# A change to a kernel

A Trainium2 kernel in raw Bass. Each change is traced through the code before it is run; then its result is given, and at the end why.

## The inputs

From the reference program:

~~~python
kernel_name = 'mk_flamingo_gated_d1_seqx_r8_f01f62'
~~~

The reference program's inputs, by name, type and shape:

~~~text
x: float32 [4, 256, 256]
fside_BxS2xS2_0: float32 [4, 256, 256]
ctx_1024: float32 [4, 256, 128]
g_xattn: float32 [1]
g_ffn: float32 [1]
L0_ffn_expert_wealth: float32 [8]
L0_ffn_conf_W: float32 [8, 256]
L0_ffn_conf_b: float32 [8]
L0_ffn_base_gate: float32 [256, 896]
L0_ffn_base_up: float32 [256, 896]
L0_ffn_base_down: float32 [896, 256]
L0_ffn_gate_A: float32 [8, 256, 64]
L0_ffn_gate_B: float32 [8, 64, 896]
L0_ffn_up_A: float32 [8, 256, 64]
L0_ffn_up_B: float32 [8, 64, 896]
L0_ffn_down_A: float32 [8, 896, 64]
L0_ffn_down_B: float32 [8, 64, 256]
~~~

## The kernel

This version passes the check below. Parts that the changes do not touch are left out, as marked.

~~~python
from contextlib import ExitStack
import concourse.bass as bass
from concourse import mybir
ALU = mybir.AluOpType
ACT = mybir.ActivationFunctionType
F32 = mybir.dt.float32
F32R = mybir.dt.float32r
I32 = mybir.dt.int32
U32 = mybir.dt.uint32
BF16 = mybir.dt.bfloat16
AX_X = mybir.AxisListType.X
P = 128
EPS = 1e-6
LN_EPS = 1e-5
QMAX = 127.0
# ... lines 16 to 21 stand in the diff
    def split_product(outs, hi, lo, whi, wlo, first, last):
        n = len(outs)
        for i in range(n):
            m.matmul(outs[i], hi, whi[i], start=first, stop=False, skip_group_check=True)
        for i in range(n):
            m.matmul(outs[i], hi, wlo[i], start=False, stop=False, skip_group_check=True)
        for i in range(n):
            ins = m.matmul(outs[i], lo, whi[i], start=False, stop=last, skip_group_check=True)
        return ins
    return split_product
def build(nc, x, fside, ctxw, g_xattn, g_ffn, wealth, conf_W, conf_b,
          base_gate, base_up, base_down, gate_A, gate_B, up_A, up_B, down_A, down_B, xn, gun, yg, out):
    NB, S, H = x.shape
    I2 = ctxw.shape[2]
    E, _, R = gate_A.shape
    I = base_gate.shape[1]
    ER = E * R
    SCALING = 16.0 / 64.0
    TB = S // P
    NT = NB * TB
    HC, EC, IC = H // P, ER // P, I // P
    IH = I // 2
    K = 2
    NG = K * NT
    PAIRS = NG * P
    G = E // GE
    GR = GE * R
    PT = pair_tiles(PAIRS, G)
    assert yg.shape[0] == PAIRS + PT * P and GR == P and NG * P == 2 * NB * S
    assert PT % 2 == 1
    assert TB == 2 and HC == 2 and I2 == P and ER == 512 and IH <= 512 and fside.shape[1] == S
    stack = ExitStack()
    with stack:
        def sem(name):
            return stack.enter_context(nc.semaphore(name))
        def sb(name, shape, dt=F32, scope=stack):
            return scope.enter_context(nc.sbuf_tensor(name, shape, dt))
        def ps(name, shape, dt=F32, scope=stack):
            return scope.enter_context(nc.psum_tensor(name, shape, dt))
        xs_all = sb("x_resid", [P, NT, H])
        ident = sb("ident", [P, P])
        identb = sb("identb", [P, P], BF16)
        WB_hi = sb("WB_hi", [P, 2, G, I], F32R)
# ... lines 65 to 76 stand in the diff
        mask = sb("mask", [P, PT, GE])
        share = sb("share", [P, K, NT])
        warm = sb("warm", [P, 1])
        gates = sb("gates", [P, 2])
        base_scope = ExitStack()
        Wbase_hi = sb("Wbase_hi", [P, 2, HC, I], F32R, base_scope)
        Wbase_lo = sb("Wbase_lo", [P, 2, HC, I], F32R, base_scope)
        part1 = ExitStack()
        with part1:
            def s1(name, shape, dt=F32):
                return sb(name, shape, dt, part1)
# ... lines 88 to 109 left out
            cW = s1("cW", [E, H])
            cWT_hi = s1("cWT_hi", [P, HC, E], F32R)
            cWT_lo = s1("cWT_lo", [P, HC, E], F32R)
            rows = s1("rows", [P, 2, E])
            gin = s1("gin", [P, 2])
            rounder = s1("rounder", [P, 2])
# ... lines 116 to 146 stand in the diff
            dif = s1("dif", [P, NT])
            quant = ExitStack()
            with quant:
                q1 = sb("q1", [P, NB, 4, H], F32, quant)
                q2 = sb("q2", [P, NB, 4, I2], F32, quant)
                q2T = sb("q2T", [P, 2, 2, S], BF16, quant)
                hq = sb("hq", [P, 2, TB, S], F32, quant)
                rowb = sb("rowb", [P, 2, S], F32, quant)
                q1T = sb("q1T", [P, 2, 2, HC, S], BF16, quant)
            quant = ExitStack()
            with quant:
                x2T_hi = sb("x2T_hi", [P, NB, 4, H], F32R, quant)[:, :, 2:4, :]
                x2T_lo = sb("x2T_lo", [P, NB, HC, S], F32R, quant)
                sb("stage_rest", [P, 8, S], F32, quant)
                brow = sb("brow", [P, 3, I], F32, quant)
# ... lines 162 to 167 stand in the diff
                return sb(name, shape, dt, part2)
            xin = s2("xin", [P, H])
            xT_hi = s2("xT_hi", [P, HC, P], F32R)
            xT_lo = s2("xT_lo", [P, HC, P], F32R)
            xa = s2("xa", [P, 2, GE, R])
            xaT_hi = s2("xaT_hi", [P, 2, P], F32R)
            xaT_lo = s2("xaT_lo", [P, 2, P], F32R)
            Wd_hi = s2("Wd_hi", [P, IC, H + GR], F32R)
            Wd_lo = s2("Wd_lo", [P, IC, H + GR], F32R)
            gb = s2("gb", [P, I])
            hbuf = s2("hbuf", [P, I])
            hT_hi = s2("hT_hi", [P, IC, P], F32R)
            hT_lo = s2("hT_lo", [P, IC, P], F32R)
            zb = s2("zb", [P, GE, R])
# ... lines 182 to 195 left out
        with psum:
            pG = ps("pG", [P, 2, 512], F32, psum)
            pU = ps("pU", [P, 2, 512], F32, psum)
            pT = ps("pT", [P, 2, 512], F32, psum)
            pY = ps("pY", [P, 512], F32, psum)
# ... lines 201 to 227 left out
        s_pickb, s_rank, s_atrow, s_attrib, s_sorted, s_plan = (sem("s_pickb"), sem("s_rank"), sem("s_atrow"), sem("s_attrib"),
# ... lines 229 to 237 left out
        s_Wd = sem("s_Wd")
        s_down, s_zc, s_zT, s_zhi, s_zlo, s_y, s_yc = (sem("s_down"), sem("s_zc"), sem("s_zT"), sem("s_zhi"), sem("s_zlo"),
# ... lines 240 to 246 left out
        def add(moves, hi, lo, width):
            chunks.append((moves, hi, lo, width))
        def add_rows(source, hi, lo):
            for i in range(2):
                cols = slice(i * IH, (i + 1) * IH)
                add([(view(len(chunks))[:, 0:IH], source[:, cols])], hi[:, cols], lo[:, cols], IH)
        for gu, w in enumerate((base_gate, base_up)):
            for c in range(HC):
                add_rows(w[c * P:(c + 1) * P, :], Wbase_hi[:, gu, c, :], Wbase_lo[:, gu, c, :])
        for c in range(HC):
            for gu, w in enumerate((gate_A, up_A)):
                add([(view(len(chunks)).rearrange("p (e r) -> p e r", e=E), w[:, c * P:(c + 1) * P, :].rearrange("e h r -> h e r"))],
                    WA_hi[:, c, gu].rearrange("p g r -> p (g r)"), WA_lo[:, c, gu].rearrange("p g r -> p (g r)"), ER)
        CH_A = len(chunks)
        for gu, w in enumerate((gate_B, up_B)):
            for g in range(G):
                add_rows(w[GE * g:GE * (g + 1)].rearrange("e r i -> (e r) i"), WB_hi[:, gu, g, :], WB_lo[:, gu, g, :])
# ... lines 264 to 270 stand in the diff
                WdB_hi[:, g:g + 2, :].rearrange("p g h -> p (g h)"), WdB_lo[:, g:g + 2, :].rearrange("p g h -> p (g h)"), 2 * H)
        CH_1 = len(chunks)
        for c0 in range(0, IC, 2):
            c1 = min(c0 + 2, IC)
            w = (c1 - c0) * H
            add([(view(len(chunks))[:, 0:w].rearrange("p (c h) -> p c h", h=H),
                  base_down[c0 * P:c1 * P, :].rearrange("(c p) h -> p c h", p=P))],
                Wd_hi[:, c0:c1, 0:H], Wd_lo[:, c0:c1, 0:H], w)
# ... lines 279 to 284 left out
            g0 = (k * NT + TB * b) * P
            return yg[g0:g0 + TB * P, :].rearrange("(t p) h -> p t h", p=P)
        def unit_of(u):
# ... lines 288 to 293 stand in the diff
            xv = x.rearrange("b (j p) h -> p (b j) h", p=P)
            for b in range(NB):
                sp.dma_start(xs_all[:, 2 * b:2 * b + 2, :], xv[:, 2 * b:2 * b + 2, :]).then_inc(d_x[b], 16)
            for b in range(NB):
                sp.wait_ge(d_x[b], 16)
            for n, (moves, _, _, _) in enumerate(chunks):
                if n >= RING:
                    sp.wait_ge(s_wlo, min(n - RING + 1, CH_1))
                for dst, src in moves:
                    sp.dma_start(dst, src).then_inc(d_raw[n % RING], 16)
# ... lines 304 to 313 left out
        def _(pool):
# ... lines 315 to 331 left out
            g.memset(onesb[:, :], 1.0).then_inc(s_onesb, 1)
            for e in range(E):
                g.memset(tiebreak[:, e:e + 1], float(E - e)).then_inc(s_tiebreak, 1)
# ... lines 335 to 337 left out
            def split_lo(n):
                _, hi, lo, width = chunks[n]
                src = raw[:, n % RING, 0:width]
                if n >= CH_1:
                    src = src.rearrange("p (c h) -> p c h", h=H)
                pool.wait_ge(s_whi, n + 1)
                g.tensor_tensor(lo, src, hi, ALU.subtract).then_inc(s_wlo, 1)
# ... lines 345 to 351 left out
            def rstd_of(b):
                pool.wait_ge(s_var, b + 1)
                vs = mv[:, TB * b:TB * (b + 1), 1]
                g.tensor_scalar(vs, vs, LN_EPS, None, ALU.add).then_inc(s_eps, 1)
                pool.wait_ge(s_eps, b + 1)
                g.tensor_tensor(rstd[:, TB * b:TB * (b + 1)], vs, expo[:, 0:1].to_broadcast([P, TB]), ALU.pow).then_inc(s_rstd, 1)
            def roots(b):
                pool.wait_ge(s_ratio, b + 1)
                g.tensor_tensor(s_rs[:, b], ratio1[:, b, :].unsqueeze(2).to_broadcast([P, HC, 2]), exponents, ALU.pow).then_inc(s_srs, 1)
            def roots2(b):
                pool.wait_ge(s_ratio2, b + 1)
                g.tensor_tensor(s_rs2[:, b, :], ratio2[:, b:b + 1].to_broadcast([P, 2]), expo[:, :], ALU.pow).then_inc(s_srs2, 1)
            def rstd2_of(b):
                pool.wait_ge(s_var2, b + 1)
                vs = mv2[:, TB * b:TB * (b + 1), 1]
                g.tensor_scalar(vs, vs, LN_EPS, None, ALU.add).then_inc(s_eps2, 1)
                pool.wait_ge(s_eps2, b + 1)
                g.tensor_tensor(rstd2[:, TB * b:TB * (b + 1)], vs, expo[:, 0:1].to_broadcast([P, TB]), ALU.pow).then_inc(s_rstd2, 1)
# ... lines 370 to 397 left out
            def gather(j):
                if j:
                    pool.wait_ge(s_xT, j)
                g.indirect_dma_start(out=xin[:, :], out_offset=None, in_=xn,
                                     in_offset=bass.IndirectOffsetOnAxis(ap=tok[:, j:j + 1], axis=0)).then_inc(d_xin, 16)
            def gather_base(j):
# ... lines 404 to 406 left out
                g.indirect_dma_start(out=bin_[:, j % 2].rearrange("p a i -> p (a i)"), out_offset=None, in_=gun,
                                     in_offset=bass.IndirectOffsetOnAxis(ap=tok[:, j:j + 1], axis=0)).then_inc(d_bin[j % 2], 16)
# ... lines 409 to 430 left out
            for b in range(0, NB, 2):
# ... lines 432 to 434 left out
                g.tensor_tensor(xs_all[:, bt, :], xs_all[:, bt, :], yr[:, 1, bt, :], ALU.add).then_inc(s_sum[b], 1)
        @block.scalar
        def _(act):
# ... lines 438 to 440 left out
            a.dma_start(gin[:, 0:1], g_xattn.rearrange("(a e) -> a e", a=1).to_broadcast([P, 1])).then_inc(d_gates, 16)
            a.dma_start(gin[:, 1:2], g_ffn.rearrange("(a e) -> a e", a=1).to_broadcast([P, 1])).then_inc(d_gates, 16)
            for b in range(NB):
                a.dma_start(q1[:, b, 2:4, :], wv[:, b]).then_inc(d_w[b], 16)
            def split(count, end=CH_1):
                for _ in range(count):
# ... lines 447 to 450 left out
                    src = raw[:, n % RING, 0:width]
                    if n >= CH_1:
                        src = src.rearrange("p (c h) -> p c h", h=H)
                    act.wait_ge(d_raw[n % RING], landed[n])
                    a.copy(hi, src).then_inc(s_whi, 1)
# ... lines 456 to 467 left out
            a.dma_start(rows[:, 0, :], conf_b.rearrange("(a e) -> a e", a=1).to_broadcast([P, E])).then_inc(d_small, 16)
            a.dma_start(rows[:, 1, :], wealth.rearrange("(a e) -> a e", a=1).to_broadcast([P, E])).then_inc(d_small, 16)
# ... lines 470 to 482 left out
            def w_row(b):
# ... lines 484 to 486 left out
                a.copy(rowb[:, 0, :], A[4 + b][:, 0:S]).then_inc(s_wrow, 1)
            def c_row(b):
# ... lines 489 to 491 left out
                a.copy(rowb[:, 1, :], A[4 + b][:, 0:S]).then_inc(s_crow, 1)
# ... lines 493 to 506 left out
            def resid(b):
                act.wait_ge(s_x2, TB * (b + 1))
                a.copy(xs_all[:, TB * b:TB * (b + 1), :].rearrange("p t h -> p (t h)"), A[b][:, :]).then_inc(s_resid, 1)
            def x2_hi(b):
                act.wait_ge(s_x2Tp, b + 1)
                a.dma_start(xn[b * S:(b + 1) * S, :].rearrange("(t p) h -> p t h", p=P), q1[:, b, 0:2, :]).then_inc(d_xn, 16)
                a.copy(x2T_hi[:, b].rearrange("p c s -> p (c s)"), A[4 + b][:, :]).then_inc(s_x2hi, 1)
            def unit_out(u):
                t, gu, i = unit_of(u)
# ... lines 516 to 521 left out
                a.copy(brow[:, k % 3, i * IH:(i + 1) * IH], unit_bank(u)[:, 0:IH]).then_inc(s_copied, 1)
                if i == 1:
                    act.wait_ge(s_copied, u + 1)
                    a.dma_start(gun[t * P:(t + 1) * P, gu * I:(gu + 1) * I], brow[:, k % 3, :]).then_inc(d_bn[k % 3], 16)
# ... lines 526 to 611 left out
            def x_hi(j):
                act.wait_ge(s_xT, j + 1)
                if not (isinstance(j, int) and j == 0):
                    act.wait_ge(s_A, j)
                if isinstance(j, int) and j == 1:
                    act.wait_ge(s_direct, 1)
                a.copy(xT_hi[:, :, :].rearrange("p c q -> p (c q)"), pX[:, 0:H]).then_inc(s_xhi, 1)
            def xa_hi(j, first=False):
                act.wait_ge(s_xaT, j + 1)
# ... lines 621 to 636 stand in the diff
            def h_hi(j, first=False):
                act.wait_ge(s_hT, j + 1)
                if not first:
                    act.wait_ge(s_down, j)
                a.copy(hT_hi[:, :, :].rearrange("p c q -> p (c q)"),
                       pT[:, :, :].rearrange("p a q -> p (a q)")[:, 0:I]).then_inc(s_hhi, 1)
            def z_hi(j, first=False):
                act.wait_ge(s_zT, j + 1)
                if not first:
# ... lines 646 to 657 stand in the diff
                if not last:
                    xa_hi(j + 1)
            x_hi(0)
            unit_out(4 * NT - 1)
            xa_hi(0, first=True)
# ... lines 663 to 665 left out
                act.wait_ge(d_bn[i], 16 * len(range(i, 2 * NT, 3)))
            act.wait_ge(s_g, 1)
            a.activation(gb[:, :].rearrange("p (a i) -> p a i", a=2), pG[:, :, 0:IH], ACT.Silu).then_inc(s_silu, 1)
            xa_hi(1)
# ... lines 670 to 676 stand in the diff
            z_hi(PT - 2)
            z_hi(PT - 1)
            for b in range(0, NB, 2):
# ... lines 680 to 684 left out
        def _(dve):
            v = nc.vector
            chains = [0]
            s_chain = sem("s_chain")
            def link(ins):
                ins.then_inc(s_chain, 1)
                chains[0] += 1
                dve.wait_ge(s_chain, chains[0])
# ... lines 693 to 712 left out
            def x_norm(b):
                dve.wait_ge(s_rstd, b + 1)
                for t in range(TB * b, TB * (b + 1)):
                    v.tensor_scalar(q1[:, b, t % TB, :], xs_all[:, t, :], mv[:, t, 0:1], rstd[:, t:t + 1],
                                    ALU.subtract, ALU.mult).then_inc(s_xn, 1)
# ... lines 718 to 727 left out
            def smooth(b):
# ... lines 729 to 731 left out
                for w in range(2):
                    qv = q1[:, b, 2 * w:2 * w + 2, :]
                    v.tensor_tensor(qv, qv, A[b][:, w * H:(w + 1) * H].unsqueeze(1).to_broadcast([P, 2, H]), ALU.mult).then_inc(s_smooth, 1)
# ... lines 735 to 750 left out
            def act_up(b):
                dve.wait_ge(s_sg, b + 1)
                v.tensor_tensor(q2[:, b, 0:2, :], A[4 + b][:, 0:2 * I2].rearrange("p (j q) -> p j q", j=TB), hq[:, b % 2, :, I2:2 * I2], ALU.mult).then_inc(s_a, 1)
            def c_max(b):
                dve.wait_ge(s_cT, b + 1)
                v.tensor_reduce(amx2[:, 1, b:b + 1], A[4 + b][:, 0:S], AX_X, ALU.max, apply_absolute_value=True).then_inc(s_camax, 1)
# ... lines 757 to 759 left out
            def a_max(b):
                dve.wait_ge(s_aT, b + 1)
                link(v.tensor_reduce(amx2[:, 0, b:b + 1], A[b][:, 0:S], AX_X, ALU.max, apply_absolute_value=True))
                v.tensor_scalar(ratio2[:, b:b + 1], amx2[:, 0, b:b + 1], rc2[:, b:b + 1], low2[:, b:b + 1],
                                ALU.mult, ALU.max).then_inc(s_ratio2, 1)
# ... lines 765 to 773 left out
            def x1_rows(b):
# ... lines 775 to 782 left out
                v.tensor_tensor(xv_, xv_, xs_all[:, 2 * b:2 * b + 2, :], ALU.add).then_inc(s_x1, 1)
# ... lines 784 to 790 left out
            def x1_norm(b):
                dve.wait_ge(s_rstd2, b + 1)
                for t in range(TB * b, TB * (b + 1)):
                    v.tensor_scalar(q1[:, b, t % TB, :], A[b][:, t % TB * H:(t % TB + 1) * H], mv2[:, t, 0:1], rstd2[:, t:t + 1],
                                    ALU.subtract, ALU.mult).then_inc(s_x2, 1)
            def x2_lo(b):
                dve.wait_ge(s_x2hi, b + 1)
                v.tensor_tensor(x2T_lo[:, b].rearrange("p c s -> p (c s)"), A[4 + b][:, :],
                                x2T_hi[:, b].rearrange("p c s -> p (c s)"), ALU.subtract).then_inc(s_x2lo, 1)
            def cW_out():
# ... lines 801 to 803 left out
                v.tensor_tensor(cWT_lo[:, :, :], pc, cWT_hi[:, :, :], ALU.subtract).then_inc(s_cWT, 1)
# ... lines 805 to 863 left out
            def row(r):
                return rows[:, r, :].unsqueeze(1).to_broadcast([P, NT, E])
            def per_tile(ap):
                return ap.unsqueeze(2).to_broadcast([P, NT, E])
            dve.wait_ge(s_conf, 1)
            dve.wait_ge(d_small, 32)
            v.tensor_tensor(bids[:, :, :], A[1][:, 0:NT * E].rearrange("p (t e) -> p t e", t=NT), row(0), ALU.add).then_inc(s_logit, 1)
            dve.wait_ge(s_sig, 1)
            dve.wait_ge(s_tiebreak, E)
            tiebreak_b = tiebreak[:, :].unsqueeze(1).to_broadcast([P, NT, E])
            link(v.tensor_tensor(bids[:, :, :], bids[:, :, :], row(1), ALU.mult))
            for k in range(K):
                link(v.tensor_reduce(best[:, k, :], bids[:, :, :], AX_X, ALU.max))
                link(v.tensor_tensor(eq[:, :, :], bids[:, :, :], per_tile(best[:, k, :]), ALU.is_equal))
                link(v.tensor_tensor(eq[:, :, :], eq[:, :, :], tiebreak_b, ALU.mult))
                link(v.tensor_reduce(key[:, :], eq[:, :, :], AX_X, ALU.max))
                link(v.tensor_tensor(pick[:, k], tiebreak_b, per_tile(key[:, :]), ALU.is_equal))
                if k == 0:
                    link(v.scalar_tensor_tensor(out=bids[:, :, :], in0=pick[:, k], scalar=-BIG, in1=bids[:, :, :],
                                                op0=ALU.mult, op1=ALU.add))
# ... lines 884 to 891 stand in the diff
            v.tensor_copy(frow[:, :], irow[:, :])
# ... lines 893 to 929 stand in the diff
            v.tensor_scalar(mask[:, :, 0], sorted_[:, 2, :], -SCALING, SCALING, ALU.mult, ALU.add)
            link(v.scalar_tensor_tensor(out=destf[:, :], in0=sorted_[:, 0, :], scalar=float(P), in1=sorted_[:, 1, :],
                                        op0=ALU.mult, op1=ALU.add))
            link(v.tensor_tensor(sorted_[:, 3, :], sorted_[:, 3, :], fpad[:, :], ALU.mult))
            link(v.tensor_tensor(destf[:, :], destf[:, :], fpad[:, :], ALU.add))
            link(v.tensor_tensor(destf[:, :], destf[:, :], sorted_[:, 3, :], ALU.subtract))
            link(v.tensor_copy(dest[:, :], destf[:, :]))
            v.tensor_scalar(tok[:, :], dest[:, :], NT * P - 1, None, ALU.bitwise_and).then_inc(s_plan, 1)
            dve.wait_ge(s_share, 2)
            v.tensor_scalar(share[:, :, :], share[:, :, :], gates[:, 1:2], None, ALU.mult).then_inc(s_share, 1)
# ... lines 940 to 942 left out
            def x_lo(j):
                dve.wait_ge(s_xhi, j + 1)
                v.tensor_tensor(xT_lo[:, :, :].rearrange("p c q -> p (c q)"), pX[:, 0:H],
                                xT_hi[:, :, :].rearrange("p c q -> p (c q)"), ALU.subtract).then_inc(s_xlo, 1)
            def mask_of(j, a):
                m_ = mask[:, j, :] if isinstance(j, int) else mask[:, bass.ds(j, 1), :].rearrange("p a e -> p (a e)")
                if a == 1:
                    return m_.unsqueeze(2).to_broadcast([P, GE, R])
                return m_.unsqueeze(1).unsqueeze(3).to_broadcast([P, a, GE, R])
            def xa_mask(j, first=False):
                dve.wait_ge(s_A, j + 1)
                if not first:
# ... lines 955 to 966 stand in the diff
                                xaT_hi[:, :, :].rearrange("p a q -> p (a q)"), ALU.subtract).then_inc(s_xalo, 1)
            def halves(ap):
                return ap.rearrange("p (a i) -> p a i", a=2)
            def g_add(j, slot):
                dve.wait_ge(s_g, j + 1)
                dve.wait_ge(d_bin[slot], 8 * j + (0, 8)[slot])
                dve.wait_ge(s_h, j)
                v.tensor_tensor(halves(gb[:, :]), pG[:, :, 0:IH], halves(bin_[:, slot, 0, :]), ALU.add).then_inc(s_gadd, 1)
            def u_add(j, slot):
                dve.wait_ge(s_u, j + 1)
                dve.wait_ge(s_hT, j)
                v.tensor_tensor(halves(hbuf[:, :]), pU[:, :, 0:IH], halves(bin_[:, slot, 1, :]), ALU.add).then_inc(s_uadd, 1)
            def h_mul(j):
                dve.wait_ge(s_silu, j + 1)
                dve.wait_ge(s_uadd, j)
                v.tensor_tensor(hbuf[:, :], hbuf[:, :], gb[:, :], ALU.mult).then_inc(s_h, 1)
            def h_lo(j):
                dve.wait_ge(s_hhi, j + 1)
                v.tensor_tensor(hT_lo[:, :, :].rearrange("p c q -> p (c q)"),
                                pT[:, :, :].rearrange("p a q -> p (a q)")[:, 0:I],
                                hT_hi[:, :, :].rearrange("p c q -> p (c q)"), ALU.subtract).then_inc(s_hlo, 1)
            def z_lo(j):
                dve.wait_ge(s_zhi, j + 1)
                v.tensor_tensor(zT_lo[:, :], pX[:, 0:P], zT_hi[:, :], ALU.subtract).then_inc(s_zlo, 1)
            def y_copy(j, first=False, source=pY[:, 0:H]):
# ... lines 992 to 994 left out
                v.tensor_copy(yb[:, :], source).then_inc(s_yc, 1)
            def tile(j, slot, back2=True, back3=True, last=False):
                if back2:
                    z_lo(j - 2)
                h_lo(j - 1)
                if back2:
                    y_copy(j - 2, not back3)
                g_add(j, slot)
                if not last:
                    x_lo(j + 1)
                u_add(j, slot)
                h_mul(j)
                if not last:
                    xa_mask(j + 1)
                    xa_lo(j + 1)
                z_mask(j - 1, not back2)
            def late_lo(n):
                _, hi, lo, width = chunks[n]
                dve.wait_ge(s_whi, n + 1)
                v.tensor_tensor(lo, raw[:, n % RING, 0:width].rearrange("p (c h) -> p c h", h=H), hi, ALU.subtract).then_inc(s_wlo2, 1)
# ... lines 1015 to 1023 left out
            dve.wait_ge(s_silu, 1)
            v.tensor_tensor(halves(hbuf[:, :]), pU[:, :, 0:IH], halves(gb[:, :]), ALU.mult).then_inc(s_h, 1)
            xa_lo(1)
            for n in range(CH_1, NCH):
# ... lines 1028 to 1041 stand in the diff
            for b in range(NB):
                dve.wait_ge(d_rows[b][0], 16)
                for t in range(TB * b, TB * (b + 1)):
                    v.scalar_tensor_tensor(out=xs_all[:, t, :], in0=yr[:, 0, t, :], scalar=share[:, 0, t:t + 1],
                                           in1=xs_all[:, t, :], op0=ALU.mult, op1=ALU.add).then_inc(s_out1, 1)
                if b % 2:
                    dve.wait_ge(d_rows[b][1], 16)
                    for t in range(TB * b, TB * (b + 1)):
                        dve.wait_ge(s_out1, t + 1)
                        ins = v.scalar_tensor_tensor(out=xs_all[:, t, :], in0=yr[:, 1, t, :], scalar=share[:, 1, t:t + 1],
                                                     in1=xs_all[:, t, :], op0=ALU.mult, op1=ALU.add)
                    ins.then_inc(s_sum[b], 1)
        @block.tensor
        def _(pe):
# ... lines 1056 to 1058 left out
            split_product = products_of(m)
# ... lines 1060 to 1163 left out
            def unit(u):
                t, gu, i = unit_of(u)
# ... lines 1166 to 1172 left out
                for c in range(HC):
                    if t == 0:
                        pe.wait_ge(s_wlo, 2 * (gu * HC + c) + i + 1)
# ... lines 1176 to 1248 left out
            logits(3)
            for u in range(10, 18):
                unit(u)
# ... lines 1252 to 1264 stand in the diff
            pe.wait_ge(s_atrow, 1)
            pe.wait_ge(s_attrib, 1)
            for g in range(NG):
                ins = m.matmul(A[6][:, 0:4 * PT], atrow[:, g, :], attrib[:, g].rearrange("p a j -> p (a j)"),
                               start=(g == 0), stop=(g == NG - 1))
            ins.then_inc(s_sorted, 1)
            for u in range(24, 4 * NT - 1):
# ... lines 1272 to 1279 stand in the diff
                    ins = m.transpose(pX[:, c * P:(c + 1) * P], xin[:, c * P:(c + 1) * P], ident[:, :])
                ins.then_inc(s_xT, 1)
# ... lines 1282 to 1288 stand in the diff
            def xa_T(j):
                pe.wait_ge(s_xac, j + 1)
                for gu in range(2):
                    ins = m.transpose(pX[:, H + gu * P:H + (gu + 1) * P], xa[:, gu].rearrange("p e r -> p (e r)"), ident[:, :])
                ins.then_inc(s_xaT, 1)
            def expand_B(j, gu, halves_, e, first=False):
                if halves_[0] == 0:
                    if gu == 0:
                        pe.wait_ge(s_xalo, j + 1)
                    if first:
                        pe.wait_ge(s_wlo, CH_B)
                    elif isinstance(j, int) and j == 1:
                        pe.wait_ge(s_h, 1)
                    else:
# ... lines 1303 to 1309 stand in the diff
            def h_T(j, first=False):
                pe.wait_ge(s_h, j + 1)
                if not first:
                    pe.wait_ge(s_hlo, j)
                for c in range(IC):
                    ins = m.transpose(pT[:, c // 4, (c % 4) * P:(c % 4 + 1) * P], hbuf[:, c * P:(c + 1) * P], ident[:, :])
                ins.then_inc(s_hT, 1)
            def down_products(j, chunks_, first=False):
                if chunks_[0] == 0:
                    pe.wait_ge(s_hlo, j + 1)
                    pe.wait_ge(s_Wd, 2 * (j + 1))
                    if first:
                        pe.wait_ge(s_wlo2, NCH - CH_1)
# ... lines 1323 to 1331 stand in the diff
                pe.wait_ge(s_zc, j + 1)
                m.transpose(pX[:, 0:P], zb[:, :, :].rearrange("p e r -> p (e r)"), ident[:, :]).then_inc(s_zT, 1)
# ... lines 1334 to 1347 stand in the diff
                pe.wait_ge(s_gadd, PT - 1)
                for c in range(IC):
                    split_product([pG[:, 0, 0:H]], hT_hi[:, c, :], hT_lo[:, c, :],
# ... lines 1351 to 1357 stand in the diff
                expand_B(j, 0, (0,), e)
                if back2:
                    z_T(j - 2)
                expand_B(j, 0, (1,), e)
                expand_B(j, 1, (0,), e)
                if back2:
                    down_B_products(j - 2, group(j - 2))
                expand_B(j, 1, (1,), e)
                if not last:
                    x_T(j + 1)
                down_products(j - 1, range(0, 3), not back2)
                if not last:
                    project_A(j + 1, group(j + 1))
                down_products(j - 1, range(3, IC - 1), not back2)
                if not last:
                    xa_T(j + 1)
                down_products(j - 1, range(IC - 1, IC), not back2)
                h_T(j)
# ... lines 1376 to 1378 left out
            project_A(0, group(0))
# ... lines 1380 to 1388 left out
            e = group(0)
            expand_B(0, 0, (0, 1), e, first=True)
            project_A(1, group(1))
            expand_B(0, 1, (0, 1), e, True)
            xa_T(1)
# ... lines 1394 to 1406 stand in the diff
            down_B_products(PT - 1, group(PT - 1), pG[:, 0, 0:H])
_INS = ['x', 'fside_BxS2xS2_0', 'ctx_1024', 'g_xattn', 'g_ffn', 'L0_ffn_expert_wealth', 'L0_ffn_conf_W', 'L0_ffn_conf_b',
        'L0_ffn_base_gate', 'L0_ffn_base_up', 'L0_ffn_base_down', 'L0_ffn_gate_A', 'L0_ffn_gate_B', 'L0_ffn_up_A',
        'L0_ffn_up_B', 'L0_ffn_down_A', 'L0_ffn_down_B']
def kernel(**inputs):
# ... lines 1412 to 1423 left out
    tiles = pair_tiles(pairs, inputs['L0_ffn_gate_A'].shape[0] // GE)
    for name, rows, cols in (("normed", tokens, shape[2]), ("base_products", tokens, 2 * inputs['L0_ffn_base_gate'].shape[1]),
                             ("results", pairs + 128 * tiles, shape[2])):
# ... lines 1427 to 1431 left out
~~~

## The check

Each version is built for the chip and then run in the instruction-level simulator with its race detector on. The run must end, and the outputs must be finite and agree with the reference within bounds. A version can fail by a data race, a semaphore race, a deadlock, NaN or inf, wrong values, a read of memory that it has not written, or a refusal by the build. The simulator fills memory that was never written with NaN and refuses most reads of bytes that still belong to an earlier tile. The race detector takes semaphore waits and drains, with what follows from them, as order. Queue order serves between TensorE's matmuls and transposes, except in the row-tile case below; on another engine it does not order a compute instruction's write after an earlier compute instruction's read, whatever the distance. It also counts as data races, when nothing orders them, two engines on one PSUM bank and 32-partition quadrant, reads included; two matmuls from different row tiles of one tiling mode into one bank and quadrant; and two Pool instructions in which different Q7 cores both read or both write the same 16 partitions, the cores being counted from each operand's start partition. A wait on an engine's compute instruction covers its earlier compute instructions. Most reads of SBUF or PSUM bytes last written under another tensor's name are refused, padding included.

## Change 1, to the kernel above

~~~diff
--- before.py
+++ after.py
@@ -16,6 +16,7 @@
 ROUND = 1.5 * 2.0 ** 23
 BIG = 3.0e38
 GE = 2
+BIGSLOT = 1024.0
 def pair_tiles(pairs, groups):
     return (pairs + groups * (P - 1)) // P
 def products_of(m):
@@ -65,12 +66,13 @@
         WB_lo = sb("WB_lo", [P, 2, G, I], F32R)
         WA_hi = sb("WA_hi", [P, HC, 2, G, GR], F32R)
         WA_lo = sb("WA_lo", [P, HC, 2, G, GR], F32R)
-        WdA_hi = sb("WdA_hi", [P, IC, G, GR], F32R)
-        WdA_lo = sb("WdA_lo", [P, IC, G, GR], F32R)
+        WdA_hi = sb("WdA_hi", [P, IC, E, R], F32R)
+        WdA_lo = sb("WdA_lo", [P, IC, E, R], F32R)
         WdB_hi = sb("WdB_hi", [P, G, H], F32R)
         WdB_lo = sb("WdB_lo", [P, G, H], F32R)
         RING, RW = 4, 512
         raw = sb("raw", [P, RING, RW])
+        eid = sb("eid", [1, PT], I32)
         gid = sb("gid", [1, PT], I32)
         dest = sb("dest", [P, PT], I32)
         tok = sb("tok", [P, PT], I32)
@@ -116,31 +118,35 @@
             bids = s1("bids", [P, NT, E])
             eq = s1("eq", [P, NT, E])
             pick = s1("pick", [P, K, NT, E])
-            pickb = s1("pickb", [P, NG, G], BF16)
+            pickb = s1("pickb", [P, NG, E], BF16)
             gp = s1("gp", [P, NG, G])
             par = s1("par", [P, NG])
             before = s1("before", [P, P])
             beforeb = s1("beforeb", [P, P], BF16)
             onesb = s1("onesb", [P, P], BF16)
-            place = s1("place", [P, NG, G])
+            count = s1("count", [P, G])
+            tiles = s1("tiles", [P, 2, G])
+            lead = s1("lead", [P, G])
+            shift = s1("shift", [P, G, GE])
+            csum = s1("csum", [P, 3, 2 * G])
+            less = s1("less", [P, G])
+            ends = s1("ends", [P, G, GE])
+            place = s1("place", [P, NG, E])
             placef = s1("placef", [P, NG])
-            ptile = s1("ptile", [P, NG])
+            slot = s1("slot", [P, NG, G])
+            slotf = s1("slotf", [P, NG])
+            step = s1("step", [P, NG])
             prow = s1("prow", [P, NG])
-            csum = s1("csum", [P, 3, 2 * G])
-            tiles_g = s1("tiles_g", [P, G])
-            start_g = s1("start_g", [P, G])
+            mixed = s1("mixed", [P, NG])
             icol = s1("icol", [P, P], I32)
             irow = s1("irow", [P, 1], I32)
             ipad = s1("ipad", [P, PT], I32)
             fcol = s1("fcol", [P, P])
             frow = s1("frow", [P, 1])
             fpad = s1("fpad", [P, PT])
-            attile = s1("attile", [P, NG, PT])
             attrib = s1("attrib", [P, NG, 4, PT], BF16)
             sorted_ = s1("sorted", [P, 4, PT])
             destf = s1("destf", [P, PT])
-            past = s1("past", [1, PT, G])
-            gidf = s1("gidf", [1, PT])
             best = s1("best", [P, 2, NT])
             key = s1("key", [P, NT])
             tiebreak = s1("tiebreak", [P, E])
@@ -162,6 +168,9 @@
             quant = ExitStack()
             with quant:
                 atrow = sb("atrow", [P, NG, P], BF16, quant)
+                attile = sb("attile", [P, NG, PT], F32, quant)
+                past = sb("past", [1, PT, E], F32, quant)
+                eidf = sb("eidf", [1, PT], F32, quant)
         part2 = ExitStack()
         with part2:
             def s2(name, shape, dt=F32):
@@ -264,7 +273,7 @@
         CH_B = len(chunks)
         for c in range(IC):
             add([(view(len(chunks)).rearrange("p (e r) -> p e r", e=E), down_A[:, c * P:(c + 1) * P, :].rearrange("e i r -> i e r"))],
-                WdA_hi[:, c].rearrange("p g r -> p (g r)"), WdA_lo[:, c].rearrange("p g r -> p (g r)"), ER)
+                WdA_hi[:, c].rearrange("p e r -> p (e r)"), WdA_lo[:, c].rearrange("p e r -> p (e r)"), ER)
         CH_DA = len(chunks)
         for g in range(0, G, 2):
             add([(view(len(chunks)).rearrange("p (g h) -> p g h", g=2), down_B[GE * g:GE * (g + 2)].rearrange("(g a) r h -> (a r) g h", a=GE))],
@@ -288,6 +297,12 @@
             return u // 4, (u // 2) % 2, u % 2
         def unit_bank(u):
             return A[4 * (u % 2)]
+        def is_mixed(j):
+            return isinstance(j, int) and j < G
+        def at(i, n=1):
+            return slice(i, i + n) if isinstance(i, int) else bass.ds(i, n)
+        def down_cols(j):
+            return H + (GR if is_mixed(j) else R)
         block = stack.enter_context(nc.Block())
         @block.sync
         def _(sp):
@@ -621,16 +636,17 @@
                 if not first:
                     act.wait_ge(s_u, j)
                 a.copy(xaT_hi[:, :, :].rearrange("p a q -> p (a q)"), pX[:, H:H + 2 * P]).then_inc(s_xahi, 1)
-            def group(j):
-                src = gid[0:1, j:j + 1] if isinstance(j, int) else gid[0:1, bass.ds(j, 1)]
-                return act.value_load(src, min_val=0, max_val=G - 1)
-            def down_A_group(j, i, g):
+            def expert(j):
+                if is_mixed(j):
+                    return GE * j
+                return act.value_load(eid[0:1, at(j)], min_val=0, max_val=E - 1)
+            def down_A_expert(j, i, e):
                 if isinstance(j, int) and j == 0:
                     act.wait_ge(s_wlo, CH_DA)
                 else:
                     act.wait_ge(s_down, j)
                 to, w = ((Wd_hi, WdA_hi), (Wd_lo, WdA_lo))[i]
-                a.copy(to[:, :, H:H + GR], w[:, :, bass.ds(g, 1), :].rearrange("p c a r -> p c (a r)")).then_inc(s_Wd, 1)
+                a.copy(to[:, :, H:down_cols(j)], w[:, :, at(e, GE if is_mixed(j) else 1), :].rearrange("p c a r -> p c (a r)")).then_inc(s_Wd, 1)
             def silu(j):
                 act.wait_ge(s_gadd, j)
                 a.activation(gb[:, :], gb[:, :], ACT.Silu).then_inc(s_silu, 1)
@@ -646,12 +662,12 @@
                     act.wait_ge(s_y, j)
                 a.copy(zT_hi[:, :], pX[:, 0:P]).then_inc(s_zhi, 1)
             def tile(j, back2=True, back3=True, last=False):
-                g = group(j - 1)
+                e = expert(j - 1)
                 h_hi(j - 1, not back2)
                 if back2:
                     z_hi(j - 2, not back3)
-                down_A_group(j - 1, 0, g)
-                down_A_group(j - 1, 1, g)
+                down_A_expert(j - 1, 0, e)
+                down_A_expert(j - 1, 1, e)
                 if not last:
                     x_hi(j + 1)
                 silu(j)
@@ -670,7 +686,9 @@
             split(NCH - CH_1, NCH)
             tile(1, back2=False)
             tile(2, back3=False)
-            with act.Fori(3, PT - 1) as j:
+            for j in range(3, G + 2):
+                tile(j)
+            with act.Fori(G + 2, PT - 1) as j:
                 tile(j)
             tile(PT - 1, last=True)
             h_hi(PT - 1)
@@ -884,8 +902,9 @@
                 else:
                     v.tensor_tensor(dif[:, :], best[:, 0, :], best[:, 1, :], ALU.subtract).then_inc(s_dif, 1)
             pick_ = pick[:, :, :, :].rearrange("p k t (g a) -> p (k t) g a", a=GE)
-            link(v.tensor_reduce(gp[:, :, :], pick_, AX_X, ALU.add))
-            v.tensor_copy(pickb[:, :, :], gp[:, :, :]).then_inc(s_pickb, 1)
+            picks = pick[:, :, :, :].rearrange("p k t e -> p (k t) e")
+            v.tensor_copy(pickb[:, :, :], picks).then_inc(s_pickb, 1)
+            v.tensor_reduce(gp[:, :, :], pick_, AX_X, ALU.add)
             v.tensor_reduce(par[:, :], pick_[:, :, :, 1], AX_X, ALU.add)
             dve.wait_ge(s_iota, 3)
             v.tensor_copy(fcol[:, :], icol[:, :])
@@ -893,37 +912,51 @@
             v.tensor_copy(fpad[:, :], ipad[:, :])
             link(v.memset(csum[:, :, :], 0.0))
             dve.wait_ge(s_rank, 1)
-            CNT = NG * G
-            def floor_of(out_, in_, plus):
-                link(v.tensor_scalar(out_, in_, 1.0 / P, plus - 0.5 + 0.5 / P, ALU.mult, ALU.add))
-                link(v.tensor_scalar(out_, out_, ROUND, ROUND, ALU.add, ALU.subtract))
-            floor_of(tiles_g[:, :], A[7][:, CNT:CNT + G], 1.0 - 1.0 / P)
-            link(v.tensor_copy(csum[:, 0, G:2 * G], tiles_g[:, :]))
-            for i, d in enumerate((1, 2)):
-                link(v.tensor_tensor(csum[:, i + 1, G:2 * G], csum[:, i, G:2 * G], csum[:, i, G - d:2 * G - d], ALU.add))
-            ends = csum[:, 2, G:2 * G]
-            link(v.tensor_tensor(start_g[:, :], ends, tiles_g[:, :], ALU.subtract))
-            link(v.scalar_tensor_tensor(out=place[:, :, :], in0=start_g[:, :].unsqueeze(1).to_broadcast([P, NG, G]), scalar=float(P),
-                                        in1=A[7][:, 0:CNT].rearrange("p (g e) -> p g e", g=NG), op0=ALU.mult, op1=ALU.add))
-            link(v.tensor_tensor(place[:, :, :], place[:, :, :], gp[:, :, :], ALU.mult))
+            CNT = NG * E
+            counts = A[7][:, CNT:CNT + E].rearrange("p (g a) -> p g a", a=GE)
+            v.tensor_scalar(tiles[:, 1, :], counts[:, :, 0], 1.0 / P, 0.5 / P - 0.5, ALU.mult, ALU.add)
+            link(v.tensor_reduce(count[:, :], counts, AX_X, ALU.add))
+            link(v.tensor_scalar(tiles[:, 0, :], count[:, :], 1.0 / P, -0.5 / P - 0.5, ALU.mult, ALU.add))
+            link(v.tensor_scalar(tiles[:, :, :], tiles[:, :, :], ROUND, ROUND, ALU.add, ALU.subtract))
+            v.scalar_tensor_tensor(out=lead[:, :], in0=tiles[:, 0, :], scalar=0.0, in1=tiles[:, 1, :], op0=ALU.max, op1=ALU.min)
+            link(v.tensor_scalar(csum[:, 0, G:2 * G], tiles[:, 0, :], 0.0, None, ALU.max))
+            v.tensor_scalar(shift[:, :, 0], lead[:, :], -float(P), None, ALU.mult)
+            v.scalar_tensor_tensor(out=shift[:, :, 1], in0=lead[:, :], scalar=-float(P), in1=counts[:, :, 0], op0=ALU.mult, op1=ALU.add)
+            v.tensor_tensor(less[:, :], lead[:, :], csum[:, 0, G:2 * G], ALU.subtract)
+            link(v.tensor_tensor(csum[:, 1, G:2 * G], csum[:, 0, G:2 * G], csum[:, 0, G - 1:2 * G - 1], ALU.add))
+            v.tensor_tensor(place[:, :, :], A[7][:, 0:CNT].rearrange("p (g e) -> p g e", g=NG),
+                            shift[:, :, :].rearrange("p g a -> p (g a)").unsqueeze(1).to_broadcast([P, NG, E]), ALU.add)
+            link(v.tensor_tensor(csum[:, 2, G:2 * G], csum[:, 1, G:2 * G], csum[:, 1, G - 2:2 * G - 2], ALU.add))
+            v.tensor_scalar(ends[:, :, 1], csum[:, 2, G:2 * G], float(G), None, ALU.add)
+            v.scalar_tensor_tensor(out=ends[:, :, 0], in0=csum[:, 2, G:2 * G], scalar=float(G), in1=less[:, :], op0=ALU.add, op1=ALU.add)
+            link(v.tensor_tensor(place[:, :, :], place[:, :, :], picks, ALU.mult))
+            v.tensor_tensor(slot[:, :, :], ends[:, :, 0].unsqueeze(1).to_broadcast([P, NG, G]), gp[:, :, :], ALU.mult)
             link(v.tensor_reduce(placef[:, :], place[:, :, :], AX_X, ALU.add))
-            floor_of(ptile[:, :], placef[:, :], 0.0)
-            link(v.scalar_tensor_tensor(out=prow[:, :], in0=ptile[:, :], scalar=-float(P), in1=placef[:, :], op0=ALU.mult, op1=ALU.add))
+            v.tensor_reduce(slotf[:, :], slot[:, :, :], AX_X, ALU.add)
+            link(v.tensor_scalar(step[:, :], placef[:, :], 1.0 / P, 0.5 / P - 0.5, ALU.mult, ALU.add))
+            link(v.tensor_scalar(step[:, :], step[:, :], ROUND, ROUND, ALU.add, ALU.subtract))
+            v.tensor_tensor(slotf[:, :], slotf[:, :], step[:, :], ALU.add)
+            v.tensor_scalar(mixed[:, :], step[:, :], 0.0, None, ALU.is_equal)
+            link(v.scalar_tensor_tensor(out=prow[:, :], in0=step[:, :], scalar=-float(P), in1=placef[:, :], op0=ALU.mult, op1=ALU.add))
             dve.wait_ge(s_made, 8)
             dve.wait_ge(d_xn, 16 * NB)
             v.tensor_tensor(atrow[:, :, :], prow[:, :].unsqueeze(2).to_broadcast([P, NG, P]),
                             fcol[:, :].unsqueeze(1).to_broadcast([P, NG, P]), ALU.is_equal).then_inc(s_atrow, 1)
-            link(v.tensor_tensor(attile[:, :, :], ptile[:, :].unsqueeze(2).to_broadcast([P, NG, PT]),
-                                 fcol[:, 0:PT].unsqueeze(1).to_broadcast([P, NG, PT]), ALU.is_equal))
+            link(v.scalar_tensor_tensor(out=slotf[:, :], in0=step[:, :], scalar=0.0, in1=slotf[:, :], op0=ALU.is_gt, op1=ALU.subtract))
+            link(v.scalar_tensor_tensor(out=slotf[:, :], in0=mixed[:, :], scalar=BIGSLOT, in1=slotf[:, :], op0=ALU.mult, op1=ALU.subtract))
+            v.tensor_tensor(attile[:, :, 0:G], gp[:, :, :], mixed[:, :].unsqueeze(2).to_broadcast([P, NG, G]), ALU.mult)
+            link(v.tensor_tensor(attile[:, :, G:PT], slotf[:, :].unsqueeze(2).to_broadcast([P, NG, PT - G]),
+                                 fcol[:, G:PT].unsqueeze(1).to_broadcast([P, NG, PT - G]), ALU.is_equal))
             v.tensor_tensor(attrib[:, :, 0, :], attile[:, :, :], fcol[:, 0:NG].unsqueeze(2).to_broadcast([P, NG, PT]), ALU.mult)
             v.tensor_scalar(attrib[:, :, 1, :], attile[:, :, :], frow[:, :], None, ALU.mult)
             v.tensor_tensor(attrib[:, :, 2, :], attile[:, :, :], par[:, :].unsqueeze(2).to_broadcast([P, NG, PT]), ALU.mult)
             v.tensor_copy(attrib[:, :, 3, :], attile[:, :, :]).then_inc(s_attrib, 1)
-            link(v.tensor_tensor(past[:, :, :], fcol[0:1, 0:PT].unsqueeze(2).to_broadcast([1, PT, G]),
-                                 ends[0:1].unsqueeze(1).to_broadcast([1, PT, G]), ALU.is_ge))
-            link(v.tensor_reduce(gidf[:, :], past[:, :, :], AX_X, ALU.add))
-            link(v.tensor_scalar(gidf[:, :], gidf[:, :], float(G - 1), None, ALU.min))
-            v.tensor_copy(gid[:, :], gidf[:, :])
+            link(v.tensor_tensor(past[:, :, :], fcol[0:1, 0:PT].unsqueeze(2).to_broadcast([1, PT, E]),
+                                 ends[0:1].rearrange("p g a -> p (g a)").unsqueeze(1).to_broadcast([1, PT, E]), ALU.is_ge))
+            link(v.tensor_reduce(eidf[:, :], past[:, :, :], AX_X, ALU.add))
+            link(v.tensor_scalar(eidf[:, :], eidf[:, :], float(E - 1), None, ALU.min))
+            link(v.tensor_copy(eid[:, :], eidf[:, :]))
+            v.tensor_scalar(gid[:, :], eid[:, :], 1, None, ALU.logical_shift_right)
             dve.wait_ge(s_sorted, 1)
             link(v.tensor_copy(sorted_[:, :, :], A[6][:, 0:4 * PT].rearrange("p (a j) -> p a j", a=4)))
             v.tensor_scalar(mask[:, :, 1], sorted_[:, 2, :], SCALING, None, ALU.mult)
@@ -955,12 +988,14 @@
                     dve.wait_ge(s_xaT, j)
                 v.tensor_tensor(xa[:, :, :, :], pX[:, H:2 * H].rearrange("p (a e r) -> p a e r", a=2, e=GE), mask_of(j, 2),
                                 ALU.mult).then_inc(s_xac, 1)
-            def z_mask(j, first=False, source=pY[:, H:H + GR]):
+            def z_mask(j, first=False, bank=pY[:, H:H + GR]):
                 dve.wait_ge(s_down, j + 1)
                 if not first:
                     dve.wait_ge(s_zT, j)
-                v.tensor_tensor(zb[:, :, :], source.rearrange("p (e r) -> p e r", e=GE), mask_of(j, 1),
-                                ALU.mult).then_inc(s_zc, 1)
+                source = bank.rearrange("p (e r) -> p e r", e=GE)
+                if not is_mixed(j):
+                    source = bank[:, 0:R].unsqueeze(1).to_broadcast([P, GE, R])
+                v.tensor_tensor(zb[:, :, :], source, mask_of(j, 1), ALU.mult).then_inc(s_zc, 1)
             def xa_lo(j):
                 dve.wait_ge(s_xahi, j + 1)
                 v.tensor_tensor(xaT_lo[:, :, :].rearrange("p a q -> p (a q)"), pX[:, H:H + 2 * P],
@@ -1028,14 +1063,15 @@
                 late_lo(n)
             tile(1, 1, back2=False)
             tile(2, 0, back3=False)
-            tile(3, 1)
-            with dve.Fori(4, PT - 2, 2) as j:
+            for j in range(3, G + 2):
+                tile(j, j % 2)
+            with dve.Fori(G + 2, PT - 2, 2) as j:
                 tile(j, 0)
                 tile(j + 1, 1)
             tile(PT - 1, (PT - 1) % 2, last=True)
             h_lo(PT - 1)
             z_lo(PT - 2)
-            z_mask(PT - 1, source=pU[:, 0, 0:GR])
+            z_mask(PT - 1, bank=pU[:, 0, 0:GR])
             y_copy(PT - 2)
             z_lo(PT - 1)
             y_copy(PT - 1, source=pG[:, 0, 0:H])
@@ -1252,13 +1288,13 @@
             pe.wait_ge(s_pickb, 1)
             pe.wait_ge(s_before, 2)
             pe.wait_ge(s_onesb, 1)
-            CNT = NG * G
+            CNT = NG * E
             pf = pickb[:, :, :].rearrange("p g e -> p (g e)")
             m.matmul(A[7][:, 0:CNT], beforeb[:, :], pf, start=True, stop=True)
             for d in range(1, NG):
-                m.matmul(A[7][:, d * G:CNT], onesb[:, :], pf[:, 0:CNT - d * G], start=False, stop=True, skip_group_check=True)
+                m.matmul(A[7][:, d * E:CNT], onesb[:, :], pf[:, 0:CNT - d * E], start=False, stop=True, skip_group_check=True)
             for g in range(NG):
-                ins = m.matmul(A[7][:, CNT:CNT + G], onesb[:, :], pickb[:, g, :], start=False, stop=(g == NG - 1), skip_group_check=True)
+                ins = m.matmul(A[7][:, CNT:CNT + E], onesb[:, :], pickb[:, g, :], start=False, stop=(g == NG - 1), skip_group_check=True)
             ins.then_inc(s_rank, 1)
             for u in range(18, 24):
                 unit(u)
@@ -1272,8 +1308,9 @@
                 unit(u)
             pe.wait_ge(s_plan, 1)
             def group(j):
-                src = gid[0:1, j:j + 1] if isinstance(j, int) else gid[0:1, bass.ds(j, 1)]
-                return pe.value_load(src, min_val=0, max_val=G - 1)
+                if is_mixed(j):
+                    return j
+                return pe.value_load(gid[0:1, at(j)], min_val=0, max_val=G - 1)
             def x_T(j):
                 pe.wait_ge(d_xin, 16 * (j + 1))
                 for c in range(HC):
@@ -1282,7 +1319,7 @@
             def project_A(j, e):
                 pe.wait_ge(s_xlo, j + 1)
                 for c in range(HC):
-                    wsl = [w[:, c, :, bass.ds(e, 1), :].rearrange("p a g r -> p a (g r)") for w in (WA_hi, WA_lo)]
+                    wsl = [w[:, c, :, at(e), :].rearrange("p a g r -> p a (g r)") for w in (WA_hi, WA_lo)]
                     ins = split_product([pX[:, H:2 * H].rearrange("p (a r) -> p a r", a=2)], xT_hi[:, c, :], xT_lo[:, c, :],
                                         [wsl[0]], [wsl[1]], c == 0, c == HC - 1)
                 ins.then_inc(s_A, 1)
@@ -1303,7 +1340,7 @@
                         pe.wait_ge((s_gadd, s_uadd)[gu], j - 1)
                 pp = (pG, pU)[gu]
                 for i in halves_:
-                    wsl = [w[:, gu, bass.ds(e, 1), i * IH:(i + 1) * IH].rearrange("p a w -> p (a w)") for w in (WB_hi, WB_lo)]
+                    wsl = [w[:, gu, at(e), i * IH:(i + 1) * IH].rearrange("p a w -> p (a w)") for w in (WB_hi, WB_lo)]
                     ins = split_product([pp[:, i, 0:IH]], xaT_hi[:, gu, :], xaT_lo[:, gu, :], [wsl[0]], [wsl[1]], not first, True)
                 if i == 1:
                     ins.then_inc((s_g, s_u)[gu], 1)
@@ -1323,9 +1360,10 @@
                     else:
                         pe.wait_ge(s_yc, j)
                         pe.wait_ge(s_zc, j)
+                w = down_cols(j)
                 for c in chunks_:
-                    ins = split_product([pY[:, 0:H + GR]], hT_hi[:, c, :], hT_lo[:, c, :],
-                                        [Wd_hi[:, c, :]], [Wd_lo[:, c, :]], c == 0, c == IC - 1)
+                    ins = split_product([pY[:, 0:w]], hT_hi[:, c, :], hT_lo[:, c, :],
+                                        [Wd_hi[:, c, 0:w]], [Wd_lo[:, c, 0:w]], c == 0, c == IC - 1)
                 if c == IC - 1:
                     ins.then_inc(s_down, 1)
             def z_T(j):
@@ -1334,14 +1372,14 @@
             def last_down_A(e):
                 pe.wait_ge(s_uadd, PT - 1)
                 pe.wait_ge(s_hhi, PT)
-                wsl = [w[:, :, bass.ds(e, 1), :].rearrange("p c a r -> p c (a r)") for w in (WdA_hi, WdA_lo)]
+                wsl = [w[:, :, at(e), :].rearrange("p c a r -> p c (a r)") for w in (WdA_hi, WdA_lo)]
                 for i in range(2):
                     for c in range(IC):
-                        m.matmul(pU[:, 0, 0:GR], hT_hi[:, c, :], wsl[i][:, c, :], start=(i == 0 and c == 0), stop=False,
+                        m.matmul(pU[:, 0, 0:R], hT_hi[:, c, :], wsl[i][:, c, :], start=(i == 0 and c == 0), stop=False,
                                  skip_group_check=True)
                 pe.wait_ge(s_hlo, PT)
                 for c in range(IC):
-                    ins = m.matmul(pU[:, 0, 0:GR], hT_lo[:, c, :], wsl[0][:, c, :], start=False, stop=(c == IC - 1),
+                    ins = m.matmul(pU[:, 0, 0:R], hT_lo[:, c, :], wsl[0][:, c, :], start=False, stop=(c == IC - 1),
                                    skip_group_check=True)
                 ins.then_inc(s_down, 1)
             def last_down():
@@ -1351,7 +1389,7 @@
                                   [Wd_hi[:, c, 0:H]], [Wd_lo[:, c, 0:H]], c == 0, c == IC - 1)
             def down_B_products(j, e, to=pY[:, 0:H]):
                 pe.wait_ge(s_zlo, j + 1)
-                wsl = [w[:, bass.ds(e, 1), :].rearrange("p a w -> p (a w)") for w in (WdB_hi, WdB_lo)]
+                wsl = [w[:, at(e), :].rearrange("p a w -> p (a w)") for w in (WdB_hi, WdB_lo)]
                 split_product([to], zT_hi[:, :], zT_lo[:, :], [wsl[0]], [wsl[1]], False, True).then_inc(s_y, 1)
             def tile(j, back2=True, last=False):
                 e = group(j)
@@ -1394,13 +1432,14 @@
             h_T(0, True)
             tile(1, back2=False)
             tile(2)
-            tile(3)
-            with pe.Fori(4, PT - 2, 2) as j:
+            for j in range(3, G + 2):
+                tile(j)
+            with pe.Fori(G + 2, PT - 2, 2) as j:
                 tile(j)
                 tile(j + 1)
             tile(PT - 1, last=True)
             z_T(PT - 2)
-            last_down_A(group(PT - 1))
+            last_down_A(pe.value_load(eid[0:1, PT - 1:PT], min_val=0, max_val=E - 1))
             down_B_products(PT - 2, group(PT - 2))
             last_down()
             z_T(PT - 1)
~~~

### Trace

1. Inventory, in diff order.
- Adds BIGSLOT.
- Views WdA_hi and WdA_lo as [P, IC, E, R], the same bytes, and adds `eid`.
- Part-1 tensors: pickb and place grow to E columns. The new ones are count, tiles, lead, shift, less, ends, slot, slotf, step and mixed. Removed are ptile, tiles_g and start_g, and gidf gives way to eidf.
- attile, past and eidf sit in the third quant scope after atrow.
- The down_A chunk views change names. The helpers is_mixed, at and down_cols are added.
- Scalar: `expert`, `down_A_expert`, static tiles up to G+1, Fori from G+2.
- Vector: new ranking arithmetic, z_mask with a broadcast source, peeled loops.
- Tensor: rank matmuls over E columns of A[7], static groups for j < G, narrower down products, last_down_A with R columns, peeled loops.

2. Sizes. GR = 128 and GE = 2 give R = 64. ER = 512 gives E = 8 and G = 4. H = 256 and S = 256. The uses of A[b] and A[4+b] fit NB = 4, so NT = 8, NG = 16 and PAIRS = 2048. PT = (2048 + 4·127)//128 = 19, odd as asserted. These values are used below.

3. Rank matmuls. CNT = 128 and the counts end at column 136, inside one bank of 512 fp32. Could the missing start flag on 128:136 add to stale data? The first matmul has start=True. The Trainium skill's PSUM page says this clears the has_written bits of the whole bank in the written quadrants, so the first count matmul overwrites and the rest add. The shifted sums move by d·E, the new row width. Operands of 0 and 1 are exact in BF16.

4. Is the tile arithmetic right at the edges? For n = 128k, tiles[0] = k − 0.5039, rounding to k−1. For n = 128k+1 it is k − 0.496, giving k. So it is ceil(n/128) − 1, and n = 0 gives −1, clamped by max. tiles[1] is floor(c0/128): at 128k the argument is k − 0.496, at 128k+127 it is k + 0.496. lead is the smaller. Expert 0 gets place r − 128·lead, and expert 1 gets r + c0 − 128·lead, from `shift[:, :, 1]`. Where lead is limited by tiles[0], c1 = 0 and n = 128k, and the remainder is exactly 128 rows, which fit. No row of a tile is taken twice.

5. Negative places: place −1 gives −0.0039 − 0.5 = −0.504, step −1. Place −128 gives −1.496, also −1. Place 0 gives −0.496, step 0. ROUND handles the negative values, its unit being 1 there.

6. Slots. ends1 = G + cumulative pure tiles, and ends0 = ends1 − (pure − lead). A negative step maps to ends0 + step, the lead tiles. A positive step should map to ends0 + step − 1. The two lines compute [step>0] − slotf, then mixed·1024 − that, which is slotf − [step>0] + 1024·mixed. Mixed pairs therefore match no column in G:PT and are placed by `attile[:, :, 0:G]` = gp·mixed. Pure tiles total at most 15 (one group with all 2048 pairs gives 15), plus 4 is 19 = PT. Nothing falls off the end.

7. The scan: csum row 0 has four zeros and then the values. Offsets 1 and 2 read 3:7 and 2:6, and the memset of all three rows supplies the zeros. The flattened ends are non-decreasing, so counting ends ≤ j gives the expert for j ≥ 4. Padding tiles give 8, clamped to 7. gid is eid shifted right by 1, integer to integer, as the existing bitwise_and on dest does with its immediate.

8. Vector ordering: which unlinked writes are read before a wait? gp and par are covered by link(memset csum). tiles[1] is covered by link(count), lead by link(csum 0), and shift and less by link(csum 1). place is covered by link(csum 2), both ends by link(place), slot by link(placef), and slotf by link(step). The slotf addition and mixed are covered by link(prow). The first half of attile is covered by link on the second. A wait on an instruction covers earlier ones, so write-after-read is ordered too: the in-place step and slotf updates follow linked instructions. eid is linked before gid reads it, and gid precedes the s_plan increment.

9. The moved memory. atrow takes bytes 0..4095 of the scope, as before. attile takes 16·19·4 = 1216 bytes from 4096, past 608, eidf 76, so all end near 6000. That is inside q1[:, 1, 0:2], bytes 4096..6143, while x2T_hi[:, 1] begins at 6144. Who still reads q1[:, 1, 0:2]? The DMA to xn does, and `dve.wait_ge(d_xn, 16 * NB)` stands before attile is written. That DMA was issued after a wait on s_x2Tp, so the transposes are finished too. The units still running read x2T_hi and x2T_lo of later b, bytes not touched. attile, past and eidf are written in full before they are read.

10. Part 1 shrinks by about 0.7 KiB (976 added, 1692 removed), so the part-2 overlay shifts relative to it. Could the early part-2 writes (xin to xaT_lo, 6144 bytes) reach x2T_hi or brow while they are in use? The printed s1 tensors alone exceed 6 KiB (cW 1024, attrib 2432, icol and fcol 1024, pick, place, before and others), so the quant area starts above that. The scalar engine waits on d_bn before writing gb. Where bin_ and yb lie is in left-out lines; bin_ is filled from gun, whose own wait is not shown.

11. Loops. PE and Vector run tiles 1, 2, static 3, 4, 5, then Fori(6, 17, 2): 6..17, then 18. Scalar runs 3, 4, 5, then 6..17, then 18. Slots: 3→1, 4→0, 5→1, 6→0. The d_bin waits: j=4 slot 0 waits 32, j=5 slot 1 waits 48, the same formula as in the loop. All three engines agree.

12. Does a loop index hide a mixed tile? At j = 6 the lowest reference is j−2 = 4, already pure. Tile 5 uses static 3 for z_mask, z_T and down_B, so is_mixed is right everywhere.

13. Down path. For j = 3, `down_cols` is 384 and the scalar engine copies experts 6:8. For j = 4 it waits s_down ≥ 4, copies one expert into 256:320, and PE uses 0:320. z_mask reads bank[:, 0:R], broadcasts to both halves, and the mask zeroes the wrong expert. s_Wd still rises by 2 a tile. The last tile fills pU 0:64 and z_mask reads exactly 64. VectorE has one PSUM tensor input there.

14. Register loads: PE reads gid and eid after `pe.wait_ge(s_plan, 1)`. Scalar's first eid load is in tile(5), behind s_xT and s_hT waits that PE raises only after s_plan. Bounds are E−1 and G−1, within the views. In these loads at() gives a width-1 slice for ints and ds otherwise.

15. Weighing. No fault was found. The riskiest new access is the write of attile over q1's bytes, closed by the d_xn wait and the x2T_hi offset. The remaining doubt is the shifted part-2 overlay and the left-out lines. The forecast is a pass.

Verdict before the run: it passes the check (chance of passing: 83 in 100).

### Result

The version passed the check. It also gave the right result on a Trainium2 chip.

## Why change 1 passed

A near version failed with a data race:

~~~text
RaceCondition: Single-core race (core 0)
READ(count) without proper synchronization with prior op WRITE(count) which is DVE instruction #178, but this READ is only synchronized with DVE instructions through #176.
Prior Instruction I-1456 : DVE TensorReduce out=[dt.float32@count_set:[[8, 128], [1, 4]]] in=[dt.float32@bank7_set+128:[[512, 128], [2, 4], [1, 2]]] op=AluOpType.add axis=AxisListType.X 
[cut]
~~~

From that version to this one (the hunks that bear on the fault; one other is left out):

~~~diff
--- before.py
+++ after.py
@@ -125,5 +125,5 @@
             beforeb = s1("beforeb", [P, P], BF16)
             onesb = s1("onesb", [P, P], BF16)
-            count = s1("count", [P, 2, G])
+            count = s1("count", [P, G])
             tiles = s1("tiles", [P, 2, G])
             lead = s1("lead", [P, G])
@@ -915,15 +915,12 @@
             CNT = NG * E
             counts = A[7][:, CNT:CNT + E].rearrange("p (g a) -> p g a", a=GE)
-            def floor_of(out_, in_):
-                link(v.tensor_scalar(out_, in_, 1.0 / P, 0.5 / P - 0.5, ALU.mult, ALU.add))
-                link(v.tensor_scalar(out_, out_, ROUND, ROUND, ALU.add, ALU.subtract))
-            v.tensor_scalar(count[:, 1, :], counts[:, :, 0], 1.0, None, ALU.mult)
-            v.tensor_reduce(count[:, 0, :], counts, AX_X, ALU.add)
-            link(v.tensor_scalar(count[:, 0, :], count[:, 0, :], -1.0, None, ALU.add))
-            floor_of(tiles[:, :, :], count[:, :, :])
+            v.tensor_scalar(tiles[:, 1, :], counts[:, :, 0], 1.0 / P, 0.5 / P - 0.5, ALU.mult, ALU.add)
+            link(v.tensor_reduce(count[:, :], counts, AX_X, ALU.add))
+            link(v.tensor_scalar(tiles[:, 0, :], count[:, :], 1.0 / P, -0.5 / P - 0.5, ALU.mult, ALU.add))
+            link(v.tensor_scalar(tiles[:, :, :], tiles[:, :, :], ROUND, ROUND, ALU.add, ALU.subtract))
             v.scalar_tensor_tensor(out=lead[:, :], in0=tiles[:, 0, :], scalar=0.0, in1=tiles[:, 1, :], op0=ALU.max, op1=ALU.min)
             link(v.tensor_scalar(csum[:, 0, G:2 * G], tiles[:, 0, :], 0.0, None, ALU.max))
             v.tensor_scalar(shift[:, :, 0], lead[:, :], -float(P), None, ALU.mult)
-            v.scalar_tensor_tensor(out=shift[:, :, 1], in0=lead[:, :], scalar=-float(P), in1=count[:, 1, :], op0=ALU.mult, op1=ALU.add)
+            v.scalar_tensor_tensor(out=shift[:, :, 1], in0=lead[:, :], scalar=-float(P), in1=counts[:, :, 0], op0=ALU.mult, op1=ALU.add)
             v.tensor_tensor(less[:, :], lead[:, :], csum[:, 0, G:2 * G], ALU.subtract)
             link(v.tensor_tensor(csum[:, 1, G:2 * G], csum[:, 0, G:2 * G], csum[:, 0, G - 1:2 * G - 1], ALU.add))
~~~

The easiest place to break was the count-to-tile chain on VectorE, where each result feeds the next instruction. This version writes `link(v.tensor_reduce(count[:, :], counts, AX_X, ALU.add))`. `link` increments `s_chain` on that instruction and waits for it before the `tensor_scalar` that reads `count`. The same wait covers the earlier unlinked write of `tiles[:, 1, :]`.

The near version had a bare `v.tensor_reduce(count[:, 0, :], counts, AX_X, ALU.add)`, and the next line read `count[:, 0, :]`. The message names DVE #178, a TensorReduce into `count_set` from `bank7_set+128`, as the prior write, with the reader synchronized only through #176. The reader is not printed in the cut message, but the code leaves one candidate: the linked `tensor_scalar` adding -1.0 is the only instruction that reads `count` before the next wait.

The message asks for synchronization between two DVE instructions, and the VectorE page of the Trainium skill gives the rule: the DRAIN does not make a same-engine read-after-write safe, and a semaphore does. The other unlinked writes here have a later `link` between them and their first reader: `lead` has the `csum` row 0 link, `shift` and `less` the row 1 link, and `slotf` the first `step` link. The replacement arithmetic also gives the right tile counts.

The trace in hindsight. The forecast was right. Step 8 decided it, with "tiles[1] is covered by link(count)": that link is what the near version lacks. Step 12 is false in "Tile 5 uses static 3 for z_mask": `tile(j)` calls `z_mask(j - 1)`, so tile 5 masks 4, and 3 is masked in tile 4; z_T and down_B do use 3. The near message confirms the assumed NG, E and G, since `bank7_set+128` with [2, 4] and [1, 2] matches CNT = 128 and four groups of two. Step 10 left `bin_`, `yb` and the wait before reading `gun` to left-out lines; the pass reports no fault there in the simulator.

To carry over. When a chain of dependent VectorE instructions is rewritten, find for every unlinked write the semaphore wait on it or on a later VectorE compute instruction (directly or by what follows from another engine's wait), or the explicit drain, that comes before its first reader; adjacency in the queue does not order a read after the write.
